# A change to a kernel

A Trainium2 kernel in raw Bass. Each change is traced through the code before it is run; then its result is given, and at the end why.

## The inputs

The reference program's inputs, by name, type and shape:

~~~text
x: float32 [64, 32, 256]
cond_2048: float32 [64, 256]
L0_cond_W_ih: float32 [256, 768]
L0_cond_W_hh: float32 [256, 768]
L0_cond_b_ih: float32 [768]
L0_cond_b_hh: float32 [768]
L0_attn_Wq: float32 [2048, 256]
L0_attn_Wk: float32 [2048, 256]
L0_attn_Wv: float32 [2048, 256]
L0_attn_Wo: float32 [256, 2048]
L0_attn_gq: float32 [128]
L0_attn_gk: float32 [128]
L0_cond2_b: float32 [256]
L0_ffn_w_gate: float32 [1024, 256]
L0_ffn_w_up: float32 [1024, 256]
L0_ffn_w_down: float32 [256, 1024]
L0_ffn_ln_weight: float32 [1024]
L1_cond_W_emb: float32 [256, 512]
L1_cond_b_emb: float32 [512]
L1_cond_g_norm: float32 [256]
L1_cond_W_qkv: float32 [256, 768]
L1_cond_g_q: float32 [16]
L1_cond_g_k: float32 [16]
L1_cond_W_out: float32 [256, 256]
L1_attn_gamma: float32 [256]
L1_attn_Wq: float32 [256, 2048]
L1_attn_Wkv: float32 [256, 256]
L1_attn_Wo: float32 [2048, 256]
L1_ffn_w_fc: float32 [1024, 256]
L1_ffn_w_proj: float32 [256, 1024]
~~~

## The kernel

This version passes the check below. Parts that the changes do not touch are left out, as marked.

~~~python
from contextlib import ExitStack
import numpy as np
import concourse.bass as bass
from concourse import mybir
F32 = mybir.dt.float32
BF16 = mybir.dt.bfloat16
I32 = mybir.dt.int32
ALU = mybir.AluOpType
ACT = mybir.ActivationFunctionType
AX = mybir.AxisListType
P = 128
B, T, D = 64, 32, 256
KD = D // P
H, HD = 16, 128
CD = 16
F = 1024
# ... lines 17 to 22 left out
NA = 8
BA = B // NA
TA = BA * T
GA = TA // P
HU = H // 2
# ... lines 28 to 34 left out
NBLK = 2 * F * D // BLK // P
# ... lines 36 to 49 left out
class Tally:
    def __init__(self, sem, per_trip):
        self.sem, self.per_trip, self.n = sem, per_trip, 0
# ... lines 53 to 58 left out
    def end_trip(self):
        assert self.n == self.per_trip, (self.sem, self.n, self.per_trip)
        self.n = 0
def layers(nc, io, out):
    with ExitStack() as ctx:
# ... lines 64 to 80 left out
        w_big = sb("w_big", [P, 4, KD * H * HD])
        gru_mem = sb("gru_mem", [P, H * CT])
        work = sb("work", [P, 13312])
        probs_t = sb("probs_t", [P, H, P])
        x_res = sb("x_res", [P, G, D])
# ... lines 86 to 91 left out
        fc_t = ffn_mem[:, 0:2 * F].rearrange("p (k n) -> p k n", k=KD)
# ... lines 93 to 96 left out
        psum = ctx.enter_context(nc.psum_tensor("psum", [P, 8, 512], F32))
        def bank(b):
            return psum[:, b, :]
# ... lines 100 to 112 left out
        w_ih = carve(gru_mem, KD * 3 * D).rearrange("p (k n) -> p k n", k=KD)
        w_hh = carve(gru_mem, KD * 3 * D).rearrange("p (k n) -> p k n", k=KD)
# ... lines 115 to 119 left out
        bias_rows = x_res[0:2].rearrange("p g d -> p (g d)")[:, 0:3 * D]
        bias_pick = stats[0:2, 0:3 * P].rearrange("p (j n) -> p j n", j=3)
        cand = probs_t[:, 0, :].rearrange("p (m b) -> p m b", m=2)
        w_emb = sb("w_emb", [P, KD * 2 * D])
        raw = gru_mem[:, 4096:6144], gru_mem[:, 6144:8192], work[:, 10752:12800]
        abs_sums = stats[:, 440:443]
        w5 = work[:, 0:NBLK * BLK]
        w5_tmp = work[:, 4096:4096 + 3 * 6 * PC].rearrange("p (u j n) -> p u j n", u=3, j=6)
# ... lines 128 to 141 left out
        hc = work[:, 0:512].rearrange("p (k n) -> p k n", k=KD)
        qk_raw = work[:, 512:4608].rearrange("p (g s n) -> p g s n", g=GA, s=2)
        v_tok = work[:, 4608:6656].rearrange("p (g n) -> p g n", g=GA)
        qk_t = work[:, 6656:8704].rearrange("p (u s h n) -> p u s h n", u=2, s=2, h=HT)
        sq = work[:, 8704:9728].rearrange("p (u n) -> p u n", u=2)
        att = work[:, 10240:10752].rearrange("p (e j) -> p e j", j=T)
        o_t = gru_mem[:, 0:H * TA].rearrange("p (h n) -> p h n", h=H)
# ... lines 149 to 153 left out
        x_t = work[:, 10752:11264].rearrange("p (k n) -> p k n", k=KD)
        y_t = work[:, 11264:11776].rearrange("p (k n) -> p k n", k=KD)
        y_tok = work[:, 11776:12288].rearrange("p (g n) -> p g n", g=GA)
        yq = work[:, 12288:12544].bitcast(BF16)
        yq_t = work[:, 12544:12800].bitcast(BF16).rearrange("p (k n) -> p k n", k=KD)
        sil = work[:, 12800:13312]
# ... lines 160 to 168 left out
        wo1 = w_all[:, 4096:8192].rearrange("p (h n) -> p h n", h=H)
# ... lines 170 to 172 left out
        o1_t = w_all[:, 11520:15616].rearrange("p (h n) -> p h n", h=H)
        y_buf = w_all[:, 15616:16128].rearrange("p (g n) -> p g n", g=GA)
        eye_pad = w_emb[:].rearrange("p (q n) -> p q n", q=4)
        square_junk = w_emb[:, 0:D]
        first_rows = work[:, 9216:9728].rearrange("p (g n) -> p g n", g=GA)
        x_c, x_r = x_in_buf, x1
        xn = work[:, 0:512].rearrange("p (g n) -> p g n", g=GA)
        xn_t = work[:, 512:1024].rearrange("p (k n) -> p k n", k=KD)
        c_qk = work[:, 1024:2048].rearrange("p (g n) -> p g n", g=GA)
        c_sq = work[:, 2048:3072].rearrange("p (g n) -> p g n", g=GA)
        c_pad = work[:, 3072:5120].rearrange("p (g e d) -> p g e d", g=GA, d=T)
        c_v = work[:, 5120:6144].rearrange("p (g h d) -> p g h d", g=GA, h=H)
        c_qk_t = work[:, 6144:7168].rearrange("p (s q n) -> p s q n", s=2, q=4)
        c_o = work[:, 7168:7680].rearrange("p (q n) -> p q n", q=4)
        c_att = work[:, 7680:8704].rearrange("p (g e j) -> p g e j", g=GA, j=T)
        x_ms, x_rms = stats[:, 0:GA], stats[:, 4:4 + GA]
        NC = GA * 2 * H
# ... lines 190 to 193 left out
        xl = work[:, 8704:9216].rearrange("p (g n) -> p g n", g=GA)
        xl_t = work[:, 9216:9728].rearrange("p (k n) -> p k n", k=KD)
        k_rot = work[:, 9728:10240].rearrange("p (s n) -> p s n", s=2)
        v1 = sb("v1", [P, GA, GB, HD])
        p1_t = work[:, 10496:11520].rearrange("p (g n) -> p g n", g=GA)
        r_att = work[:, 11520:12544].rearrange("p (g e j) -> p g e j", g=GA, j=T)
        q_cos = gru_mem[:, 0:4096].rearrange("p (h n) -> p h n", h=H)
        q_sin = gru_mem[:, 4096:8192].rearrange("p (h n) -> p h n", h=H)
        w5_back = gru_mem[:, 0:NBLK * BLK]
        x3_buf = work[:, 12544:13056].rearrange("p (g n) -> p g n", g=GA)
        h2_t = h_all[:, 0, 1:T + 1, :].rearrange("p t b -> p (t b)").rearrange("p (f n) -> p f n", f=KF)
        states = h_all[:, 1, 1:T + 1, :].rearrange("p t b -> p (t b)")
        x3_t = states[:, 0:512].rearrange("p (k n) -> p k n", k=KD)
        y3_t = states[:, 512:1024].rearrange("p (k n) -> p k n", k=KD)
# ... lines 208 to 240 left out
        wb_in, w_out_in, xc_in, xr_in, y_out = (sem(n) for n in ("wb_in", "w_out_in", "xc_in", "xr_in", "y_out"))
# ... lines 242 to 249 left out
        xl_turned, xlt_on, kv_sum, kr_on, v1_on, qh_sum, q_on, sc_sum, s1_on, z1_on, e1_on, p1_on, pv1_sum, o1_on, \
            wo1_sum, x3_on = \
            (tally(n, k) for n, k in (
                ("xl_turned", 1), ("xlt_on", 1), ("kv_sum", 2), ("kr_on", 1), ("v1_on", 1), ("qh_sum", H), ("q_on", H),
                ("sc_sum", GA), ("s1_on", GA), ("z1_on", GA), ("e1_on", GA), ("p1_on", GA), ("pv1_sum", BA),
                ("o1_on", BA), ("wo1_sum", GA), ("x3_on", GA)))
        x3_turned, xt2_on, conv2_on, fc_sum, relu_on, h2_on, pj_sum, y_on = \
            (tally(n, k) for n, k in (
                ("x3_turned", 1), ("xt2_on", 1), ("conv2_on", 2 * T), ("fc_sum", KF), ("relu_on", KF), ("h2_on", KF),
                ("pj_sum", 1), ("y_on", 1)))
        c_step, r_step = tally("c_step", 26), tally("r_step", 11)
# ... lines 261 to 266 stand in the diff
            return 0 if isinstance(c, int) and c == 0 else 6
        def rz(u):
            return psum[:, 2 * u, :].rearrange("p (m s b) -> p m s b", m=4, s=2)
        def nin(u):
            return psum[:, 2 * u + 1, 0:256].rearrange("p (m s b) -> p m s b", m=2, s=2)
        def nhid(u):
            return psum[:, 2 * u + 1, 256:512].rearrange("p (m s b) -> p m s b", m=2, s=2)
        @block.sync
        def _(sp):
# ... lines 276 to 307 left out
            sp.dma_start(x_c, out[:, GA:2 * GA, :]).then_inc(xc_in, 16)
# ... lines 309 to 313 left out
            sp.dma_start(x_r, out[:, 0:GA, :]).then_inc(xr_in, 16)
            def load_c(c):
                sp.wait_ge(xn_on.sem, c)
                sp.dma_start(x_c, out[:, bass.ds(c * GA, GA), :]).then_inc(xc_in, 16)
            def load_r(c):
                sp.wait_ge(x3_on.sem, c * GA)
                sp.dma_start(x_r, out[:, bass.ds(c * GA, GA), :]).then_inc(xr_in, 16)
            def store(c):
                sp.wait_ge(y_on.sem, c + 1)
                sp.dma_start(out[:, bass.ds(c * GA, GA), :], y_buf).then_inc(y_out, 16)
# ... lines 324 to 336 left out
        def _(pe):
# ... lines 338 to 385 left out
            def tile(j, index, parity, g, h0):
                if not (isinstance(index, int) and index < 2):
                    pe.wait_ge(proj_kept.sem, index - 1)
                for k in range(KD):
                    at = k * H * HD + h0 * HD
# ... lines 391 to 449 left out
            def down(c, g):
# ... lines 451 to 454 left out
                for f in range(KF):
                    mm = pe.matmul(bank(7)[:, 0:D], hq_t[:, f, :], down_q[:, f, :], start=(f == 0), stop=(f == KF - 1))
                mm.then_inc(down_sum.sem, 1)
            def turn_x1(c):
                pe.wait_ge(x1_on.sem, GA * c + GA)
                for k in range(KD):
                    for g in range(GA):
                        mm = pe.transpose(bank(7)[:, k * TA + g * P:k * TA + (g + 1) * P],
# ... lines 463 to 471 left out
            def turn_yq(c):
                pe.wait_ge(yq_on.sem, c + 1)
                for k in range(KD):
                    for g in range(GA):
                        mm = pe.transpose(bank_bf(7)[:, k * TA + g * P:k * TA + (g + 1) * P],
                                          yq[:, g * D + k * P:g * D + (k + 1) * P], ident_bf[:])
                mm.then_inc(yq_turned.sem, 1)
            def residual(c, groups):
                for g in groups:
                    for h in range(H):
                        mm = pe.matmul(bank(wo_bank(c) + g)[:, 0:D], o_t[:, h, g * P:(g + 1) * P],
                                       w_big[:, 3, h * D:(h + 1) * D], start=(h == 0), stop=(h == H - 1))
                    mm.then_inc(wo_sum.sem, 1)
            def chunk(i, attend, ffn, more):
                c = i - 1
                first = isinstance(i, int) and i == 0
# ... lines 488 to 493 left out
                if ffn:
                    pe.wait_ge(ot_on.sem, PAIRS * 2 * i)
                    if not (isinstance(c, int) and c == 0):
# ... lines 497 to 581 left out
            def cond_qk(g):
                for k in range(KD):
                    mm = pe.matmul(bank(5), xn_t[:, k, g * P:(g + 1) * P], w_qkv[:, k, 0:2 * D],
                                   start=(k == 0), stop=(k == KD - 1))
                mm.then_inc(cqkv_sum.sem, 1)
            def cond_v():
                for g in range(GA):
                    for k in range(KD):
                        mm = pe.matmul(bank(4)[:, g * D:(g + 1) * D], xn_t[:, k, g * P:(g + 1) * P],
                                       w_qkv[:, k, 2 * D:3 * D], start=(k == 0), stop=(k == KD - 1))
                mm.then_inc(cqkv_sum.sem, 1)
            def cond_turn(c, g):
# ... lines 594 to 596 left out
                for s in range(2):
                    for q in range(4):
                        mm = pe.transpose(bank(4 + s)[:, q * P:(q + 1) * P],
                                          c_pad[:, g, (s * H + 4 * q):(s * H + 4 * q + 4), :], ident[:])
# ... lines 601 to 619 left out
            def cond_project(c, g):
                pe.wait_ge(co_on.sem, GA * c + g + 1)
                for q in range(4):
                    mm = pe.matmul(bank(c_bank(c) + 1)[:, g * D:(g + 1) * D], c_o[:, q, :], w_out[:, q, :], start=(q == 0), stop=(q == 3))
                mm.then_inc(cw_sum.sem, 1)
            def q_heads(c, heads):
                for h in heads:
# ... lines 627 to 630 left out
                    elif h >= 4:
                        pe.wait_ge(q_on.sem, H * c + h - 3)
                    for k in range(KD):
                        mm = pe.matmul(bank((h + 2) % 4)[:, 0:TA], wq1[:, k, h * HD:(h + 1) * HD], xl_t[:, k, :],
                                       start=(k == 0), stop=(k == KD - 1))
                    mm.then_inc(qh_sum.sem, 1)
            def rot_scores(c, g):
                pe.wait_ge(q_on.sem, H * c + H)
# ... lines 639 to 652 left out
            def rot_project(c, g, heads):
                pe.wait_ge(o1_on.sem, BA * c + BA)
                for h in heads:
                    mm = pe.matmul(bank(2 + g)[:, 0:D], o1_t[:, h, g * P:(g + 1) * P], wo1[:, h, :],
                                   start=(h == 0), stop=(h == H - 1), skip_group_check=True)
                if heads[-1] == H - 1:
                    mm.then_inc(wo1_sum.sem, 1)
            def fc(c):
                for f in range(KF):
# ... lines 662 to 668 stand in the diff
                for k in range(KD):
# ... lines 670 to 675 stand in the diff
                    pe.wait_ge(cs_on.sem, 2 * GA * c)
                channels_first(bank(4), xn).then_inc(xn_turned.sem, 1)
            def chunk1(i, cond, rot, ffn, prep):
                ci, ni = i + 1, i - 1
                if rot:
                    pe.wait_ge(xl_on.sem, i + 1)
                    channels_first(bank(0), xl).then_inc(xl_turned.sem, 1)
                if cond:
# ... lines 684 to 692 stand in the diff
                        for k in range(KD):
                            mm = pe.matmul(bank(1)[:, j * TA:(j + 1) * TA], w_kv[:, k, j * HD:(j + 1) * HD], xl_t[:, k, :],
                                           start=(k == 0), stop=(k == KD - 1))
                    mm.then_inc(kv_sum.sem, 1)
                if cond:
                    pe.wait_ge(cqkv_kept.sem, 3 * ci + 1)
                    cond_qk(1)
                if rot:
# ... lines 701 to 706 left out
                if cond:
                    pe.wait_ge(cqkv_kept.sem, 3 * ci + 3)
                    cond_turn(ci, 0)
                if rot:
                    q_heads(i, (10, 11, 12))
                if cond:
                    cond_scores(ci, 0, 0)
                if rot:
                    q_heads(i, (13, 14, 15))
                if cond:
                    cond_scores(ci, 0, 1)
                if rot:
                    rot_scores(i, 0)
                    rot_scores(i, 1)
                if cond:
# ... lines 722 to 724 left out
                if rot:
                    rot_outputs(i, 0)
                    rot_outputs(i, 1)
                if cond:
                    cond_outputs(ci, 0)
                if rot:
                    rot_project(i, 0, range(0, 8))
                if cond:
                    cond_project(ci, 0)
                    cond_outputs(ci, 1)
                if rot:
                    rot_project(i, 0, range(8, H))
# ... lines 737 to 749 stand in the diff
                    for g in range(GA):
                        for f in range(KF):
                            mm = pe.matmul(bank(6)[:, g * D:(g + 1) * D], h2_t[:, f, g * P:(g + 1) * P], proj_t[:, f, :],
                                           start=(f == 0), stop=(f == KF - 1))
                    mm.then_inc(pj_sum.sem, 1)
            c = NA - 1
            turn_rows(0)
            pe.wait_ge(wb_in, 16 * 4)
# ... lines 758 to 772 left out
            pe.wait_ge(w_out_on.sem, 1)
            cond_outputs(0, 0)
            pe.wait_ge(yqt_on.sem, c + 1)
            gate_up(c, 0)
            cond_project(0, 0)
            cond_outputs(0, 1)
            gate_up(c, 1)
# ... lines 780 to 791 stand in the diff
            pe.wait_ge(x2_on.sem, NA * GA)
            chunk1(0, True, True, False, True)
            with pe.Fori(0, NA - 3) as last:
                chunk1(last + 1, True, True, True, True)
            chunk1(NA - 2, True, True, True, False)
            chunk1(NA - 1, False, True, True, False)
            chunk1(NA, False, False, True, False)
        @block.scalar
        def _(act):
# ... lines 801 to 803 left out
            def recurrence(quad, first, last):
                for step in range(4):
# ... lines 806 to 831 left out
                    if step == 3 and not last:
                        absolute(quad + 1, last=isinstance(quad, int) and quad == T // 4 - 2)
            def absolute(quad, last=False):
                act.wait_ge(w5_based.sem, quad + 1)
                if not (isinstance(quad, int) and quad == 0):
# ... lines 837 to 839 left out
                if last:
                    ins = act.activation(last_piece, w5[:, quad * PC:(quad + 1) * PC], ACT.Copy)
                ins.then_inc(shr_pre.sem, 1)
            def raised(quad, g, begin, end):
                if begin == 0:
                    if g == 0:
                        act.wait_ge(shr_pre.sem, quad + 1)
                    if not (isinstance(quad, int) and quad == 0):
# ... lines 848 to 851 left out
            def scaled(quad, g, begin, end):
                if begin == 0 and not (isinstance(quad, int) and quad == 0 and g < 2):
                    act.wait_ge(rest_pool.sem, quad * REST + (0, REST_END[0] - REST, REST_END[0])[g])
                for j, n in list(enumerate(GROUPS[g][BY_DVE[g]:]))[begin:end]:
                    act.activation(w5_scaled[g][j], w5_abs, ACT.Copy, scale=float(1.0 / SHRINKS[n]))\
# ... lines 857 to 869 left out
            const_on.raised_by(act.activation(ident_bf[:], ident[:], ACT.Copy))
            def keep_tile(dst, index, parity):
                act.wait_ge(proj_sum.sem, index + 1)
                act.activation(dst, bank(parity), ACT.Copy).then_inc(proj_kept.sem, 1)
# ... lines 874 to 886 left out
            def take_scores(unit, n):
                act.wait_ge(s_sum.sem, unit * PAIRS + n + 1)
                if not (isinstance(unit, int) and unit == 0) and n == 0:
                    act.wait_ge(p_on.sem, unit)
                for b in range(GB):
                    q = slice(b * T, (b + 1) * T)
                    src = bank(4 + n % 2)[q, :].rearrange("p (h j) -> p h j", h=HT)[:, :, b * T:(b + 1) * T]
                    ins = act.activation(att[q, n * HT:(n + 1) * HT, :], src, ACT.Copy)
                ins.then_inc(s_on.sem, 1)
            def keep_turned(unit, n):
# ... lines 897 to 899 left out
                act.activation(qk_t[:, n % 2, 0], bank(2), ACT.Copy)
                act.activation(qk_t[:, n % 2, 1], bank(3), ACT.Copy, scale=cols[:, GK0:GK0 + 1]).then_inc(t_on.sem, 1)
# ... lines 902 to 904 left out
            def keep_outputs(unit, u, tiles):
                for n in tiles:
# ... lines 907 to 909 left out
                    act.activation(o_t[:, h0:h0 + HT, g * P:(g + 1) * P],
                                   bank(4 + n % 2).rearrange("p (h n) -> p h n", h=HT), ACT.Copy).then_inc(ot_on.sem, 1)
# ... lines 912 to 922 left out
            def keep_hidden(c, g):
# ... lines 924 to 926 left out
                act.activation(hq_t.rearrange("p f n -> p (f n)"), bank_bf(6), ACT.Copy).then_inc(hqt_on.sem, 1)
            def keep_x1(c):
                act.wait_ge(x1_turned.sem, c + 1)
                act.activation(x_t.rearrange("p k n -> p (k n)"), bank(7), ACT.Copy).then_inc(xt_on.sem, 1)
            def keep_y(c):
                act.wait_ge(y_turned.sem, c + 1)
                act.activation(y_tok.rearrange("p g n -> p (g n)"), bank(6), ACT.Copy).then_inc(ytok_on.sem, 1)
            def keep_yq(c):
                act.wait_ge(yq_turned.sem, c + 1)
                act.activation(yq_t.rearrange("p k n -> p (k n)"), bank_bf(7)[:, 0:KD * TA], ACT.Copy)\
# ... lines 937 to 946 left out
            def chunk(i, attend, ffn, more):
                c = i - 1
                first = isinstance(i, int) and i == 0
# ... lines 950 to 1027 left out
            def keep_w5(tiles):
                for n in tiles:
                    act.wait_ge(w5_turned.sem, n + 1)
                    src = bank(2 + n % 2).rearrange("p (j n) -> p j n", j=4)
                    if n < 4:
                        dst = fc_t[:, :, 2 * n * P:(2 * n + 2) * P].rearrange("p k (o n) -> p o k n", o=2)
# ... lines 1034 to 1037 left out
                    w5_kept.raised_by(act.activation(dst, src, ACT.Copy))
            def row_squares(c):
                act.wait_ge(xc_in, 16 * c + 16)
                for g in range(GA):
                    if not (isinstance(c, int) and c == 0 and g == 0):
                        act.wait_ge(xs_on.sem, GA * c + g)
                    act.activation(square_junk, rows_of(c)[:, g, :], ACT.Square, accum_out=x_ms[:, g:g + 1]).then_inc(xs_on.sem, 1)
            def keep_cond_qk(c, g, n):
                act.wait_ge(cqkv_sum.sem, 3 * c + n)
                act.activation(c_qk[:, g, :], bank(5), ACT.Copy).then_inc(cqkv_kept.sem, 1)
            def keep_cond_v(c):
                act.wait_ge(cqkv_sum.sem, 3 * c + 2)
                for g in range(GA):
                    ins = act.activation(c_v[:, g, :, 0:CD], bank(4)[:, g * D:(g + 1) * D]
                                         .rearrange("p (h d) -> p h d", d=CD), ACT.Copy)
                ins.then_inc(cqkv_kept.sem, 1)
            def keep_cond_turned(c, g):
                act.wait_ge(cturned.sem, GA * c + g + 1)
                act.activation(c_qk_t[:, 0].rearrange("p q n -> p (q n)"), bank(4), ACT.Copy)
                act.activation(c_qk_t[:, 1].rearrange("p q n -> p (q n)"), bank(5), ACT.Copy).then_inc(ct_on.sem, 1)
            def take_cond_scores(c, g, half):
                act.wait_ge(cs_sum.sem, 2 * GA * c + 2 * g + half + 1)
                if half == 0 and not (isinstance(c, int) and c == 0):
                    act.wait_ge(cp_on.sem, GA * c - GA + g + 1)
                for b in range(GB):
                    q = slice(b * T, (b + 1) * T)
                    src = psum[q, 4:6, :].rearrange("p r (h j) -> p (r h) j", h=4)[:, :, b * T:(b + 1) * T]
                    ins = act.activation(c_att[q, g, 8 * half:8 * half + 8, :], src, ACT.Copy)
# ... lines 1066 to 1069 left out
            def keep_cond_outputs(c, g):
                act.wait_ge(cpv_sum.sem, GA * c + g + 1)
                if not (isinstance(c, int) and c == 0 and g == 0):
                    act.wait_ge(cw_sum.sem, GA * c + g)
                act.activation(c_o.rearrange("p q n -> p (q n)"), bank(c_bank(c)), ACT.Copy).then_inc(co_on.sem, 1)
            def rot_exps(c, g):
                act.wait_ge(z1_on.sem, GA * c + g + 1)
                act.activation(r_att[:, g], r_att[:, g], ACT.Exp).then_inc(e1_on.sem, 1)
            def keep_rot_outputs(c, g):
                if g == 0 and not (isinstance(c, int) and c == 0):
                    act.wait_ge(wo1_sum.sem, GA * c)
                for n in range(g * GB, (g + 1) * GB):
# ... lines 1082 to 1087 stand in the diff
                    if f >= 2:
                        act.wait_ge(h2_on.sem, KF * c + f - 1)
                    act.activation(relu[:, f % 2, :], bank(f % 2)[:, 0:TA], ACT.Relu).then_inc(relu_on.sem, 1)
            def chunk1(i, cond, rot, ffn, prep):
                ci, ni = i + 1, i - 1
                if rot:
                    act.wait_ge(xl_turned.sem, i + 1)
                    for k in range(KD):
                        ins = act.activation(xl_t[:, k, :], bank(0)[:, k * TA:(k + 1) * TA], ACT.Copy,
                                             scale=cols[:, GM0 + k:GM0 + k + 1])
                    ins.then_inc(xlt_on.sem, 1)
# ... lines 1099 to 1107 stand in the diff
                    act.wait_ge(kv_sum.sem, 2 * i + 2)
                    for b in range(GB):
                        q = slice(b * T, (b + 1) * T)
                        ins = act.activation(v1[q, :, b, :], bank(0)[q, 0:GA * HD].rearrange("p (g n) -> p g n", g=GA), ACT.Copy)
                    ins.then_inc(v1_on.sem, 1)
                if cond:
# ... lines 1114 to 1117 left out
                if rot:
                    rot_exps(i, 0)
                if cond:
                    take_cond_scores(ci, 1, 0)
                if rot:
                    rot_exps(i, 1)
                if cond:
                    take_cond_scores(ci, 1, 1)
                    cond_exps(ci, 0)
                if rot:
                    keep_rot_outputs(i, 0)
                    keep_rot_outputs(i, 1)
                if cond:
                    cond_exps(ci, 1)
                    keep_cond_outputs(ci, 0)
# ... lines 1133 to 1138 stand in the diff
            for n in range(QK_TILES):
                keep_qk(0, True, (n,))
                if n >= 2:
                    act.wait_ge(ss_on.sem, n - 1)
                act.wait_ge(proj_kept.sem, n + 1)
                part = qk_raw[:, n // 4, n // 2 % 2, n % 2 * 512:(n % 2 + 1) * 512]
# ... lines 1145 to 1189 left out
        def _(pool):
# ... lines 1191 to 1235 left out
            def times_scale(quad):
                piece = last_piece if isinstance(quad, int) and quad == PIECES - 1 else w5[:, bass.ds(quad * PC, PC)]
# ... lines 1238 to 1247 left out
            def squares(unit, tiles):
                for n in tiles:
                    g, j, half = n // 4, n // 2 % 2, n % 2
                    pool.wait_ge(proj_kept.sem, unit * TILES + n + 1)
                    if not (isinstance(unit, int) and unit == 0 and n < 2):
# ... lines 1253 to 1280 left out
            def norm_rms(c):
                pool.wait_ge(lv_on.sem, c + 1)
                pool.tensor_tensor(l_r, l_ms, minus_half[:, 0:GA], ALU.pow).then_inc(lr_on.sem, 1)
# ... lines 1284 to 1287 left out
            def chunk1(i, cond, rot, ffn, prep):
                if cond:
                    cond_squares(i + 1)
                if cond:
                    norm_rms(i + 1)
# ... lines 1293 to 1298 left out
            chunk(0, True, False, True)
            with pool.Fori(0, NA - 2) as last:
                chunk(last + 1, True, True, True)
            chunk(NA - 1, True, True, False)
            pool.wait_ge(pv_sum.sem, UNITS * PAIRS)
            pads_on.raised_by(pool.memset(c_pad, 0.0))
            pads_on.raised_by(pool.memset(c_v, 0.0))
# ... lines 1306 to 1314 stand in the diff
            chunk1(NA - 2, True, True, True, False)
            chunk1(NA - 1, False, True, True, False)
            chunk1(NA, False, False, True, False)
        @block.vector
        def _(dve):
            def link(ins, step=prep_step, trip=0, fill=None):
                step.raised_by(ins)
# ... lines 1322 to 1324 left out
            def conv(c, lags, x, y, in_on, halves, conv_on, bias):
                for lag in lags:
                    for k in range(KD):
                        tap = taps[:, k, B - 1 - lag:B - lag]
                        src = x[:, k, :].rearrange("p (b t) -> p b t", t=T)
                        dst = y[:, k, :].rearrange("p (b t) -> p b t", t=T)
                        if lag == 0:
                            if k < halves:
                                dve.wait_ge(in_on.sem, c * halves + k + 1)
                            ins = dve.tensor_scalar(dst, src, tap, bias[:, k:k + 1] if bias is not None else None,
                                                    ALU.mult, ALU.add if bias is not None else ALU.bypass)
                        else:
                            dve.wait_ge(conv_on.sem, 2 * T * c + KD * lag + k - 1)
                            ins = dve.scalar_tensor_tensor(dst[:, :, lag:], src[:, :, :T - lag], tap,
                                                           dst[:, :, lag:], ALU.mult, ALU.add)
                        ins.then_inc(conv_on.sem, 1)
            def rsqrt(link_up, y, x, tmp):
                link_up(dve.tensor_scalar(tmp.bitcast(I32), x.bitcast(I32), 1, None, ALU.logical_shift_right))
                link_up(dve.tensor_scalar(y.bitcast(I32), tmp.bitcast(I32), -1.0, float(0x5f3759df), ALU.mult, ALU.add))
                for _ in range(3):
                    link_up(dve.tensor_tensor(tmp, y, y, ALU.mult))
                    link_up(dve.scalar_tensor_tensor(tmp, tmp, -0.5, x, ALU.mult, ALU.mult))
                    link_up(dve.scalar_tensor_tensor(y, tmp, 1.5, y, ALU.add, ALU.mult))
# ... lines 1348 to 1352 left out
            def piece_in(quad):
# ... lines 1354 to 1356 left out
                if not (isinstance(quad, int) and quad == 0):
# ... lines 1358 to 1362 left out
                in_step.end_trip()
            def piece_out(quad):
                def slink(ins):
                    link(ins, out_step, quad)
                piece = last_piece if isinstance(quad, int) and quad == PIECES - 1 else w5[:, bass.ds(quad * PC, PC)]
# ... lines 1368 to 1372 left out
                slink(dve.scalar_tensor_tensor(pick, pick, 2.0, shrinks.unsqueeze(2).broadcast_to([P, NS, PB]),
                                               ALU.mult, ALU.add))
# ... lines 1375 to 1379 left out
                slink(dve.tensor_scalar(piece, piece, MAGIC, MAGIC, ALU.add, ALU.subtract))
                out_step.end_trip()
            def errors(quad, g):
                if not (isinstance(quad, int) and quad == PIECES - 1 and g == 2):
                    dve.wait_ge(sq_pool.sem, 3 * quad + g + 1)
                dve.wait_ge(sq_act.sem, 3 * quad + g + 1)
                dve.tensor_reduce(err[:, GROUPS[g][0]:GROUPS[g][-1] + 1, :].rearrange("p s b -> p (s b)"),
                                  blocks(w5_tmp[:, g, 0:len(GROUPS[g]), :].rearrange("p j n -> p (j n)")),
                                  AX.X, ALU.add).then_inc(shr_err.sem, 1)
            def round_off(quad, g):
# ... lines 1390 to 1393 left out
                last = isinstance(quad, int) and quad == PIECES - 1 and g == 2
                for j, n in enumerate(GROUPS[g][:None if last else BY_DVE[g]]):
                    tmp = w5_tmp[:, g, j, :]
                    ins = dve.scalar_tensor_tensor(tmp, w5_abs, -float(1.0 / SHRINKS[n]), tmp, ALU.mult, ALU.add)
                ins.then_inc(rest_dve.sem, 1)
            def recurrence(quad, first, last):
                for step in range(4):
# ... lines 1401 to 1406 left out
                    dve.scalar_tensor_tensor(cand, gates[:, 0:2], 1.0, nhid(u)[:, :, s, :], ALU.add, ALU.mult)\
                        .then_inc(cand_in.sem, 1)
                    dve.wait_ge(cand_in.sem, 2 * t + 1)
                    dve.scalar_tensor_tensor(cand, cand, 0.5, nin(u)[:, :, s, :], ALU.mult, ALU.add)\
                        .then_inc(cand_in.sem, 1)
                    dve.scalar_tensor_tensor(keep, gates[:, 2:4], 1.0, h_old, ALU.add, ALU.mult).then_inc(carry_on.sem, 1)
                    dve.tensor_scalar(fresh, gates[:, 2:4], -0.5, 0.5, ALU.mult, ALU.add).then_inc(carry_on.sem, 1)
# ... lines 1414 to 1419 left out
                    dve.scalar_tensor_tensor(h_new, keep, 0.5, fresh, ALU.mult, ALU.add).then_inc(h_on.sem, 1)
# ... lines 1421 to 1445 left out
            for m in range(4):
                src = bank(5)[:, m * B:(m + 1) * B]
                if m < KD:
                    link(dve.tensor_scalar(film[:, 0, m, :], src, cols[:, BE0 + m:BE0 + m + 1], 1.0, ALU.add, ALU.add))
                    film_on.raised_by(dve.tensor_scalar(film[:, 0, m, :], film[:, 0, m, :],
                                                        cols[:, GN0 + m:GN0 + m + 1], None, ALU.mult))
                else:
                    film_on.raised_by(dve.tensor_scalar(film[:, 1, m - KD, :], src, cols[:, BE0 + m:BE0 + m + 1], None,
                                                        ALU.add))
# ... lines 1455 to 1458 left out
            def ternary():
                dve.wait_ge(raw_sum_all.sem, 1)
                link(dve.tensor_scalar(cols[:, WM0:WM0 + 3], bank(7)[:, 0:3], 1.0 / (F * D), 1e-5, ALU.mult, ALU.max))
                link(dve.reciprocal(cols[:, WM0 + 3:WM0 + 6], cols[:, WM0:WM0 + 3]))
                for j, dst in enumerate((gate_q, up_q, down_q)):
                    link(dve.tensor_scalar(raw[j], raw[j], cols[:, WM0 + 3 + j:WM0 + 4 + j], MAGIC, ALU.mult, ALU.add))
                    link(dve.tensor_scalar(raw[j], raw[j], MAGIC, 1.0, ALU.subtract, ALU.min))
                    ternary_on.raised_by(dve.tensor_scalar(dst.rearrange("p a b -> p (a b)"), raw[j], -1.0, None, ALU.max))
            def sums(unit, tiles):
                for n in tiles:
# ... lines 1469 to 1471 left out
                    dve.tensor_reduce(qk_ms[:, at:at + HT], sq[:, n % 2, :].rearrange("p (h d) -> p h d", d=HD),
                                      AX.X, ALU.add).then_inc(ss_on.sem, 1)
            def inverse_rms(unit):
# ... lines 1475 to 1477 left out
                nlink(dve.tensor_scalar(qk_ms, qk_ms, 1.0 / HD, 1e-5, ALU.mult, ALU.add))
                rsqrt(nlink, qk_r, qk_ms, qk_tmp)
                norm_step.end_trip()
# ... lines 1481 to 1485 left out
            def soft_in(unit):
# ... lines 1487 to 1492 left out
                ulink(dve.tensor_tensor(att, att, mask.unsqueeze(1).broadcast_to([P, H, T]), ALU.add))
                ulink(dve.tensor_reduce(row_max, att, AX.X, ALU.max))
                dve.tensor_tensor(att, att, per_row(row_max, T), ALU.subtract).then_inc(z_on.sem, 1)
            def soft_out(unit, first):
# ... lines 1497 to 1499 left out
                ulink(dve.tensor_reduce(row_sum, att, AX.X, ALU.add))
                ulink(dve.reciprocal(row_sum, row_sum))
                ulink(dve.tensor_tensor(att, att, per_row(row_sum, T), ALU.mult))
                soft_step.end_trip()
# ... lines 1504 to 1511 left out
            def quantise_y(c, flink):
# ... lines 1513 to 1519 left out
                for g in range(GA):
                    ins = dve.tensor_scalar(y_tok[:, g, :], y_tok[:, g, :], y_scale[:, g:g + 1], MAGIC, ALU.mult, ALU.add)
# ... lines 1522 to 1539 left out
            def quantise_hidden(c, g, flink):
                dve.wait_ge(hss_on.sem, GA * c + g + 1)
                dve.tensor_scalar(h_ms, h_ss, 1.0 / F, 1e-6, ALU.mult, ALU.add).then_inc(hms_on.sem, 1)
# ... lines 1543 to 1549 left out
                flink(dve.tensor_scalar(hid_w, hid_w, h_f, MAGIC, ALU.mult, ALU.add))
# ... lines 1551 to 1553 left out
            def add_ffn(c, g):
                dve.wait_ge(down_sum.sem, GA * c + g + 1)
                dve.scalar_tensor_tensor(x1[:, g, :], bank(7)[:, 0:D], h_as[g], x1[:, g, :], ALU.mult, ALU.add)\
                    .then_inc(x2_on.sem, 1)
            def add_attention(c, g):
                dve.wait_ge(wo_sum.sem, GA * c + g + 1)
                dve.tensor_tensor(x1[:, g, :], bank(wo_bank(c) + g)[:, 0:D], x_in_buf[:, g, :], ALU.add).then_inc(x1_on.sem, 1)
            def chunk(i, attend, ffn, more):
                c = i - 1
                first = isinstance(i, int) and i == 0
# ... lines 1564 to 1578 left out
                if ffn:
                    dve.wait_ge(x_in, 16 * c + 16)
                    if not (isinstance(c, int) and c == 0):
# ... lines 1582 to 1584 left out
                    conv(c, range(T), x_t, y_t, xt_on, 1, conv_on, cols[:, B0:B0 + KD])
# ... lines 1586 to 1608 left out
                if attend and not more:
                    dve.wait_ge(w_out_in, 16 * 2)
                    w_out_on.raised_by(dve.tensor_tensor(w_out, w_out, eye_pad, ALU.add))
# ... lines 1612 to 1618 left out
                if ffn:
                    add_ffn(c, 1)
                    ffn_step.end_trip()
# ... lines 1622 to 1625 left out
            def normalise_rows(c):
                dve.wait_ge(xs_on.sem, GA * c + GA)
                dve.tensor_scalar(x_ms, x_ms, 1.0 / D, 1e-6, ALU.mult, ALU.add).then_inc(xms_on.sem, 1)
# ... lines 1629 to 1632 left out
            def film_rows(c, clink):
# ... lines 1634 to 1636 left out
                for j, op in ((0, ALU.mult), (1, ALU.add)):
                    for k in range(KD):
                        src = bank(4)[:, k * TA:(k + 1) * TA] if j == 0 else xn_t[:, k, :]
                        ins = dve.tensor_tensor(by_sequence(xn_t[:, k, :]), by_sequence(src), of_sequence(j, k), op)
                    if j == 0:
                        clink(ins)
                ins.then_inc(xnt_on.sem, 1)
            def cond_rms(c, clink):
                for g in range(GA):
                    dve.wait_ge(csq_on.sem, GA * c + g + 1)
                    dve.tensor_reduce(c_ms[:, 32 * g:32 * g + 32], c_sq[:, g, :].rearrange("p (e d) -> p e d", d=CD),
                                      AX.X, ALU.add).then_inc(css_on.sem, 1)
                dve.wait_ge(css_on.sem, GA * c + GA)
                clink(dve.tensor_scalar(c_ms, c_ms, 1.0 / CD, 1e-6, ALU.mult, ALU.add))
                rsqrt(clink, c_r, c_ms, c_tmp)
            def cond_norm(c, g, clink):
                part = c_qk[:, g, :].rearrange("p (e d) -> p e d", d=CD)
                clink(dve.tensor_tensor(c_pad[:, g, :, 0:CD], part, per_row(c_r[:, 32 * g:32 * g + 32], CD), ALU.mult))
                dve.tensor_tensor(c_pad[:, g, H:, 0:CD], c_pad[:, g, H:, 0:CD],
                                  gqk_row[:, 0:1, :].broadcast_to([P, H, CD]), ALU.mult).then_inc(cqn_on.sem, 1)
            def cond_soft_in(c, g, clink):
                dve.wait_ge(cs_on.sem, 2 * GA * c + 2 * g + 2)
                clink(dve.tensor_reduce(c_max, c_att[:, g], AX.X, ALU.max))
                dve.tensor_tensor(c_att[:, g], c_att[:, g], per_row(c_max, T), ALU.subtract).then_inc(cz_on.sem, 1)
            def cond_soft_out(c, g, clink):
                dve.wait_ge(ce_on.sem, GA * c + g + 1)
                clink(dve.tensor_reduce(c_sum, c_att[:, g], AX.X, ALU.add))
                clink(dve.reciprocal(c_sum, c_sum))
                clink(dve.tensor_tensor(c_att[:, g], c_att[:, g], per_row(c_sum, T), ALU.mult))
                if isinstance(c, int) and c == 0 and g == 0:
# ... lines 1667 to 1673 left out
            def layer_norm(c, clink):
                dve.wait_ge(cw_sum.sem, GA * c + GA)
                for g in range(GA):
                    ins = dve.bn_stats(l_bn[:, g, :], bank(c_bank(c) + 1)[:, g * D:(g + 1) * D])
                clink(ins)
                dve.tensor_tensor(l_mean, l_bn[:, :, 1], l_bn[:, :, 4], ALU.add)
                dve.tensor_tensor(l_var, l_bn[:, :, 2], l_bn[:, :, 5], ALU.add)
                clink(dve.tensor_tensor(l_d, l_bn[:, :, 1], l_bn[:, :, 4], ALU.subtract))
                dve.tensor_scalar(l_mean, l_mean, 0.5, None, ALU.mult)
                dve.tensor_scalar(l_var, l_var, 1.0 / D, 1e-5, ALU.mult, ALU.add)
                clink(dve.scalar_tensor_tensor(l_d, l_d, 0.25, l_d, ALU.mult, ALU.mult))
                dve.tensor_tensor(l_ms, l_var, l_d, ALU.add).then_inc(lv_on.sem, 1)
                dve.wait_ge(lr_on.sem, c + 1)
                for g in range(GA):
                    ins = dve.tensor_scalar(xl[:, g, :], bank(c_bank(c) + 1)[:, g * D:(g + 1) * D], l_mean[:, g:g + 1], l_r[:, g:g + 1],
                                            ALU.subtract, ALU.mult)
                ins.then_inc(xl_on.sem, 1)
            def turn_k(c, rlink):
                dve.wait_ge(kv_sum.sem, 2 * c + 1)
                for j, tabs in enumerate(((cos_k, sin_k2), (sin_k, cos_k2))):
                    for s in range(2):
                        ins = dve.tensor_tensor(by_sequence((k_rot, k_tmp)[j][:, s, :]),
                                                by_sequence(bank(1)[:, j * TA:(j + 1) * TA]),
                                                of_step(tabs[s], BA), ALU.mult)
                rlink(ins)
                dve.tensor_tensor(k_rot.rearrange("p s n -> p (s n)"), k_rot.rearrange("p s n -> p (s n)"),
                                  k_tmp.rearrange("p s n -> p (s n)"), ALU.add).then_inc(kr_on.sem, 1)
            def turn_q(c, heads):
                for h in heads:
                    dve.wait_ge(qh_sum.sem, H * c + h + 1)
                    src = by_sequence(bank((h + 2) % 4)[:, 0:TA])
# ... lines 1705 to 1708 left out
            def rot_soft_in(c, g, rlink):
                att1 = r_att[:, g]
                dve.wait_ge(sc_sum.sem, GA * c + g + 1)
                if not (isinstance(c, int) and c == 0):
# ... lines 1713 to 1715 left out
                rlink(dve.tensor_tensor(att1, att1, of_step(mask, H), ALU.add))
                rlink(dve.tensor_reduce(r_max, att1, AX.X, ALU.max))
                dve.tensor_tensor(att1, att1, per_row(r_max, T), ALU.subtract).then_inc(z1_on.sem, 1)
            def rot_soft_out(c, g, rlink):
                att1 = r_att[:, g]
                dve.wait_ge(e1_on.sem, GA * c + g + 1)
                rlink(dve.tensor_reduce(r_sum, att1, AX.X, ALU.add))
# ... lines 1723 to 1728 stand in the diff
                    link(ins, c_step, ci)
# ... lines 1730 to 1737 stand in the diff
                        next(heads, None)
                if rot:
                    turn_k(i, rlink)
                    turn_heads(1)
                if cond:
                    cond_rms(ci, lambda ins: link(ins, c_step, ci, heads))
                    cond_norm(ci, 0, clink)
                    turn_heads(1)
                    cond_norm(ci, 1, clink)
# ... lines 1747 to 1750 left out
                turn_heads(H)
                if rot:
# ... lines 1753 to 1755 left out
                if cond:
                    cond_soft_in(ci, 0, clink)
                if rot:
                    rot_soft_out(i, 1, rlink)
                if cond:
                    cond_soft_out(ci, 0, clink)
                    cond_soft_in(ci, 1, clink)
                conv2(range(4, 10))
                if cond:
                    cond_soft_out(ci, 1, clink)
                conv2(range(10, T))
                if cond:
                    layer_norm(ci, clink)
                    c_step.end_trip()
# ... lines 1770 to 1787 stand in the diff
            normalise_k(0)
            errors(PIECES - 1, 2)
            piece_out(PIECES - 1)
            chunk(0, True, False, True)
            with dve.Fori(0, NA - 2) as last:
                chunk(last + 1, True, True, True)
            chunk(NA - 1, True, True, False)
            def clink(ins):
                link(ins, c_step, 0)
            def flink(ins):
                link(ins, ffn_step, NA - 1)
            def conv1(lags):
                conv(NA - 1, lags, x_t, y_t, xt_on, 1, conv_on, cols[:, B0:B0 + KD])
            c = NA - 1
            film_rows(0, clink)
# ... lines 1803 to 1807 left out
            cond_rms(0, clink)
            dve.wait_ge(pads_on.sem, 4)
            cond_norm(0, 0, clink)
            cond_norm(0, 1, clink)
            conv1(range(8, T))
            cond_soft_in(0, 0, clink)
            quantise_y(c, flink)
            cond_soft_out(0, 0, clink)
            cond_soft_in(0, 1, clink)
            cond_soft_out(0, 1, clink)
# ... lines 1818 to 1829 stand in the diff
            ffn_step.end_trip()
            dve.wait_ge(w5_kept.sem, 8)
            chunk1(0, True, True, False, True)
            with dve.Fori(0, NA - 3) as last:
                chunk1(last + 1, True, True, True, True)
            chunk1(NA - 2, True, True, True, False)
            chunk1(NA - 1, False, True, True, False)
# ... lines 1837 to 1846 left out
def host_layouts(inp):
    a = {k: np.asarray(v) for k, v in inp.items()}
    x, cond = a["x"], a["cond_2048"]
# ... lines 1850 to 1857 left out
    def heads_padded(w):
        padded = np.zeros((4, T, 4, D), np.float32)
        padded[:, :CD] = w.reshape(4, 4, CD, D).transpose(1, 2, 0, 3)
        return np.ascontiguousarray(padded.reshape(P, 4, D))
# ... lines 1862 to 1864 left out
    return {
        "x_steps": np.ascontiguousarray(x.reshape(B, T, KD, P).transpose(3, 2, 1, 0)).reshape(P, KD, T * B),
        "x_tok": np.ascontiguousarray(x.reshape(NTRIP * G, P, D).transpose(1, 0, 2)),
        "condT": np.ascontiguousarray(cond.reshape(B, KD, P).transpose(2, 1, 0)),
# ... lines 1869 to 1894 left out
        "eye_pad": heads_padded(np.eye(D, dtype=np.float32)),
    }
def kernel(**inputs):
# ... lines 1898 to 1902 left out
    out = nc.dram_tensor("out", (P, NTRIP * G, D), F32, kind="ExternalOutput").ap()
    layers(nc, io, out)
    got = run_bass_kernel_spmd(nc, [arrays], core_ids=[0]).results[0]["out"]
    return np.ascontiguousarray(got.reshape(P, NTRIP * G, D).transpose(1, 0, 2)).reshape(B, T, D)
~~~

## The check

Each version is built for the chip and then run in the instruction-level simulator with its race detector on. The run must end, and the outputs must be finite and agree with the reference within bounds. A version can fail by a data race, a semaphore race, a deadlock, NaN or inf, wrong values, a read of memory that it has not written, or a refusal by the build. The simulator fills memory that was never written with NaN and refuses most reads of bytes that still belong to an earlier tile.

## Change 1, to the kernel above

~~~diff
--- before.py
+++ after.py
@@ -261,6 +261,10 @@
         block = ctx.enter_context(nc.Block())
         def rows_of(c):
             return first_rows if isinstance(c, int) and c == 0 else x_c
+        def ffn1(c):
+            if isinstance(c, int) and c == NA - 1:
+                return x_c, *(work[:, j * 512:(j + 1) * 512].rearrange("p (k n) -> p k n", k=KD) for j in range(2))
+            return x3_buf, x3_t, y3_t
         def wo_bank(c):
             return 0 if isinstance(c, int) and c == NA - 1 else 6
         def c_bank(c):
@@ -662,7 +666,7 @@
                     if f >= 2:
                         pe.wait_ge(relu_on.sem, KF * c + f - 1)
                     for k in range(KD):
-                        mm = pe.matmul(bank(f % 2)[:, 0:TA], fc_t[:, k, f * P:(f + 1) * P], y3_t[:, k, :],
+                        mm = pe.matmul(bank(f % 2)[:, 0:TA], fc_t[:, k, f * P:(f + 1) * P], ffn1(c)[2][:, k, :],
                                        start=(k == 0), stop=(k == KD - 1))
                     mm.then_inc(fc_sum.sem, 1)
             def channels_first(dst, src):
@@ -670,6 +674,9 @@
                     for g in range(GA):
                         mm = pe.transpose(dst[:, k * TA + g * P:k * TA + (g + 1) * P], src[:, g, k * P:(k + 1) * P], ident[:])
                 return mm
+            def turn_x3(c):
+                pe.wait_ge(x3_on.sem, GA * c + GA)
+                channels_first(bank(7), ffn1(c)[0]).then_inc(x3_turned.sem, 1)
             def turn_rows(c):
                 pe.wait_ge(xn_on.sem, c + 1)
                 if not (isinstance(c, int) and c == 0):
@@ -684,9 +691,8 @@
                     pe.wait_ge(xnt_on.sem, ci + 1)
                     cond_qk(0)
                     cond_v()
-                if ffn:
-                    pe.wait_ge(x3_on.sem, GA * ni + GA)
-                    channels_first(bank(7), x3_buf).then_inc(x3_turned.sem, 1)
+                if ffn and rot:
+                    turn_x3(ni)
                 if rot:
                     pe.wait_ge(xlt_on.sem, i + 1)
                     for j in range(2):
@@ -737,13 +743,15 @@
                 if cond:
                     cond_project(ci, 1)
                 if rot:
-                    rot_project(i, 1, range(0, 10))
+                    rot_project(i, 1, range(0, 10 if cond else H))
+                if rot and not cond:
+                    turn_x3(i)
                 if ffn:
                     pe.wait_ge(conv2_on.sem, 2 * T * ni + 2 * T)
                     fc(ni)
                 if prep:
                     turn_rows(i + 2)
-                if rot:
+                if rot and cond:
                     rot_project(i, 1, range(10, H))
                 if ffn:
                     pe.wait_ge(h2_on.sem, KF * ni + KF)
@@ -780,12 +788,12 @@
             cond_project(0, 1)
             gate_up(c, 2)
             gate_up(c, 3)
-            turn_rows(1)
             pe.wait_ge(w5_again, 16)
             turn_w5(range(0, 2))
             down_turn(c, 0)
             turn_w5(range(2, 4))
             down(c, 0)
+            turn_rows(1)
             down_turn(c, 1)
             down(c, 1)
             turn_w5(range(4, 8))
@@ -1082,6 +1090,9 @@
                     act.wait_ge(pv1_sum.sem, BA * c + n + 1)
                     act.activation(o1_t[:, :, n * T:(n + 1) * T], bank(2 + n % 2).rearrange("p (h i) -> p h i", h=H),
                                    ACT.Copy).then_inc(o1_on.sem, 1)
+            def keep_x3(c):
+                act.wait_ge(x3_turned.sem, c + 1)
+                act.activation(ffn1(c)[1].rearrange("p k n -> p (k n)"), bank(7), ACT.Copy).then_inc(xt2_on.sem, 1)
             def relus(c):
                 for f in range(KF):
                     act.wait_ge(fc_sum.sem, KF * c + f + 1)
@@ -1099,9 +1110,8 @@
                 if cond:
                     keep_cond_qk(ci, 0, 1)
                     keep_cond_v(ci)
-                if ffn:
-                    act.wait_ge(x3_turned.sem, ni + 1)
-                    act.activation(x3_t.rearrange("p k n -> p (k n)"), bank(7), ACT.Copy).then_inc(xt2_on.sem, 1)
+                if ffn and rot:
+                    keep_x3(ni)
                 if cond:
                     keep_cond_qk(ci, 1, 3)
                 if rot:
@@ -1133,6 +1143,8 @@
                     keep_cond_outputs(ci, 1)
                 if prep:
                     row_squares(i + 2)
+                if rot and not cond:
+                    keep_x3(i)
                 if ffn:
                     relus(ni)
             act.wait_ge(shr_err.sem, 3 * PIECES - 1)
@@ -1306,9 +1318,9 @@
             pads_on.raised_by(pool.memset(v1[:], 0.0))
             cond_squares(0)
             hidden_rms(NA - 1, 0)
-            norm_rms(0)
             row_rms(1)
             hidden_rms(NA - 1, 1)
+            norm_rms(0)
             chunk1(0, True, True, False, True)
             with pool.Fori(0, NA - 3) as last:
                 chunk1(last + 1, True, True, True, True)
@@ -1723,6 +1735,12 @@
                 rlink(dve.reciprocal(r_sum, r_sum))
                 rlink(dve.tensor_tensor(att1, att1, per_row(r_sum, T), ALU.mult))
                 dve.transpose(p1_t[:, g, :], att1.rearrange("p e j -> p (e j)")).then_inc(p1_on.sem, 1)
+            def add_attention1(c):
+                dve.wait_ge(xr_in, 16 * c + 16)
+                for g in range(GA):
+                    dve.wait_ge(wo1_sum.sem, GA * c + g + 1)
+                    dve.tensor_tensor(ffn1(c)[0][:, g, :], bank(2 + g)[:, 0:D], x_r[:, g, :], ALU.add)\
+                        .then_inc(x3_on.sem, 1)
             def chunk1(i, cond, rot, ffn, prep):
                 ci, ni = i + 1, i - 1
                 def clink(ins):
@@ -1730,8 +1748,8 @@
                 def rlink(ins):
                     link(ins, r_step, i)
                 def conv2(lags):
-                    if ffn:
-                        conv(ni, lags, x3_t, y3_t, xt2_on, 1, conv2_on, None)
+                    if ffn and rot:
+                        conv(ni, lags, *ffn1(ni)[1:], xt2_on, 1, conv2_on, None)
                 heads = turn_q(i, range(H)) if rot else iter(())
                 def turn_heads(n):
                     for _ in range(2 * n):
@@ -1770,18 +1788,19 @@
                 if prep:
                     normalise_rows(i + 2)
                     film_rows(i + 2, lambda ins: link(ins, c_step, i + 2))
+                if rot and not cond:
+                    add_attention1(i)
+                    conv(i, range(T), *ffn1(i)[1:], xt2_on, 1, conv2_on, None)
                 if ffn:
                     dve.wait_ge(y_out, 16 * ni + 16)
                     dve.wait_ge(pj_sum.sem, ni + 1)
-                    dve.tensor_tensor(y_buf.rearrange("p g n -> p (g n)"), bank(6), x3_buf.rearrange("p g n -> p (g n)"),
-                                      ALU.add).then_inc(y_on.sem, 1)
-                if rot:
-                    dve.wait_ge(xr_in, 16 * i + 16)
+                    dve.tensor_tensor(y_buf.rearrange("p g n -> p (g n)"), bank(6),
+                                      ffn1(ni)[0].rearrange("p g n -> p (g n)"), ALU.add).then_inc(y_on.sem, 1)
+                if rot and cond:
                     if ffn:
                         dve.wait_ge(y_on.sem, ni + 1)
-                    for g in range(GA):
-                        dve.wait_ge(wo1_sum.sem, GA * i + g + 1)
-                        dve.tensor_tensor(x3_buf[:, g, :], bank(2 + g)[:, 0:D], x_r[:, g, :], ALU.add).then_inc(x3_on.sem, 1)
+                    add_attention1(i)
+                if rot:
                     r_step.end_trip()
             sums(0, range(QK_TILES))
             inverse_rms(0)
@@ -1818,12 +1837,12 @@
             hidden(c, 0, (0, 1))
             weigh(c, 0)
             quantise_hidden(c, 0, flink)
-            layer_norm(0, clink)
-            c_step.end_trip()
             hidden(c, 1, (0, 1))
             weigh(c, 1)
             normalise_rows(1)
             quantise_hidden(c, 1, flink)
+            layer_norm(0, clink)
+            c_step.end_trip()
             film_rows(1, lambda ins: link(ins, c_step, 1))
             add_ffn(c, 0)
             add_ffn(c, 1)
~~~

### Trace

1. The diff, hunk by hunk.
   - `ffn1(c)`: for the integer `NA - 1 = 7`, x3 is in `x_c`, x3_t in `work[:, 0:512]` and y3_t in `work[:, 512:1024]`. Otherwise the old buffers are used.
   - `fc` reads `ffn1(c)[2]`.
   - `turn_x3(c)` waits x3_on, writes bank 7 and raises x3_turned.
   - PE `chunk1`: the early turn only when `ffn and rot`. With `rot and not cond`, all 16 heads are projected, then `turn_x3(i)` comes before `fc(ni)`.
   - PE tail: `turn_rows(1)` moves behind `down(c, 0)`.
   - ACT: `keep_x3` early when `ffn and rot`, and again before `relus` when `rot and not cond`.
   - Pool: `norm_rms(0)` moves behind `row_rms(1)` and `hidden_rms(NA - 1, 1)`.
   - DVE: `add_attention1`. In chunk1(7) it and a whole conv for 7 come before the y addition for 6. `conv2` runs only with `ffn and rot`.
   - DVE tail: `layer_norm(0)` moves behind the second `quantise_hidden`.

2. Aliases of `ffn1(7)`. `x_c` was last read by `row_squares(7)` and `normalise_rows(7)`, run as `i + 2` in chunk1(5), the last trip of `Fori(0, NA - 3)`. DVE waited xs_on there, so ACT's read is over before DVE writes `x_c` in chunk1(7). `work[:, 0:512]` is `xn`, read by `turn_rows(7)` in chunk1(5). `work[:, 512:1024]` is `xn_t`, read by PE in chunk1(6). ACT writes `work[:, 0:512]` only after x3_turned = 8, raised by a later PE instruction. DVE writes `work[:, 512:1024]` after xt2_on = 8. Both overwrites are ordered, and each new buffer is written before it is read.

3. Could chunk1(7) deadlock? PE finishes `rot_project(7, 1, range(0, 16))`, giving wo1_sum = 16, then waits `x3_on >= 2*7+2 = 16`. DVE has finished conv2 of 6, waits wo1_sum 15 and 16, and raises x3_on to 16. It needs xr_in >= 128; `load_r(7)` waits x3_on >= 14, from chunk1(6). PE turns, ACT's `keep_x3(7)` meets x3_turned = 8, and DVE's conv meets xt2_on = 8. ACT reaches this before `relus(6)`, and PE reaches `fc(6)` after the turn. The queues agree; no cycle.

4. Counts. conv2_on: conv of 6 ends at 448, conv of 7 runs from 449 to 512. `fc(6)` waits 2*32*6+64 = 448 and `fc(7)` waits 512. One engine makes all increments, in order. x3_turned, xt2_on and x3_on still grow by 1, 1 and 2 per chunk. r_step still ends only with `rot`; `add_attention1` makes no links. These close.

5. Bank 7 in chunk1(7): `turn_x3(6)` wrote it and `keep_x3(6)` read it. The second turn waits x3_on = 16, which DVE raises after conv2 of 6, which waited xt2_on = 7. So ACT's read is over. No cond work uses bank 7 there.

6. The tail. Pool's new order is hidden_rms 0, row_rms 1, hidden_rms 1, norm_rms 0. DVE asks in the order quantise_hidden 0, normalise_rows 1, quantise_hidden 1, layer_norm 0: the same. PE's `turn_rows(1)` needs xn_on = 2, which precedes `film_rows(1)` on DVE, and `add_ffn(c, 0)` follows `film_rows`. `down(c, 0)` needs neither, and a `down(c, 1)` held for `add_ffn(c, 0)` comes after `turn_rows(1)` on PE. `layer_norm(0)` reads bank 1 later than before; the printed writers between are banks 2 and 3 (`turn_w5`), 4 (`turn_rows`), 6 (`down_turn`) and 7 (`down`). The banks of `gate_up` and the place of the `l_*` statistics are left out. In c_step, layer_norm's links still precede those of `film_rows(1)`. No fault shows.

7. What ordering did the removed arrangement carry? Before, x3 of chunk c was written only after `dve.wait_ge(y_on.sem, ni + 1)`, thus after the y addition for c-1. Then x3_on, turn, conv, `fc(c)` and the projection into bank 6 all followed that addition. For c = 7, `add_attention1(7)` and its conv now precede that addition, and the y_on wait is under `rot and cond`. Which accesses relied on this chain?
   - x3_buf: x3 of 7 goes to `x_c`, so y for 6 still reads an untouched `x3_buf`. Closed.
   - h2_t: h2 of 7 follows relu, which follows `fc(7)` on PE, after the projection of 6 in PE's queue. The Trainium skill's TensorE page states that matmuls start and complete in program order, so those reads are done. Closed.
   - bank 6: DVE reads it for y of 6, and PE writes it in the projection of 7. This stays open for the next step.

8. Bank 6 with numbers. At the end of chunk1(7) DVE does conv of 7 (conv2_on = 512), then waits `y_out >= 16*6+16 = 112` and `pj_sum >= 7`, then reads `bank(6)` into `y_buf`. PE raises pj_sum to 7 and enters chunk1(8) with cond, rot and prep false. It runs `pe.wait_ge(conv2_on.sem, 512)`, already met by an increment before the y addition; `fc(7)`, whose only waits are relu_on; `pe.wait_ge(h2_on.sem, KF*7+KF)`; then `pe.matmul(bank(6)[:, g * D:(g + 1) * D], ..., start=(f == 0), ...)`. No y_on wait is printed between.

9. Can h2_on or relu_on bring DVE's read into the order? `relus(7)` on ACT waits only fc_sum and h2_on. The raiser of h2_on is in left-out lines; the printed DVE lines after the convolutions do not raise it, and four left-out Pool lines stand just before Pool's `chunk1`, room for a loop with one wait and one product. A y_on wait there would have been redundant before, since the old chain gave the order. On the printed lines nothing makes PE's projection of 7 wait for DVE's read of 6. The DVE read may also be held on y_out while a store drains, as PE proceeds.

10. Weight of that pair. The access is a VectorE read and a TensorE write of the same bank 6, all quadrants, same bytes. The Trainium skill's PSUM page says such overlap is not arbitrated, raises `PSUM_COLLISION` and returns wrong data, and asks for a semaphore guard by bank. Timing may usually put the read first, since `fc(7)` and the squares take long, but an order by timing is not an ordering, and the race detector is on.

11. Weighing. The moved buffers, the semaphore counts and the new queue order hold. The one open pair is DVE's y addition for chunk 6 reading bank 6 against PE's projection for chunk 7 writing it, since the new early conv severs the old chain. The forecast is a data race on PSUM bank 6; what could still save the version is an unseen wait in h2_on's producer.

Verdict before the run: it fails with a data race (chance of passing: 12 in 100).

### Result

The version failed with a data race.

~~~text
PsumBankConflict: PSUM bank conflict (core 0): PE WRITE(psum) and the earlier DVE READ(psum) both use PSUM bank 6, partitions 0-31, and nothing orders them: the earlier instruction is DVE instruction #3120 and engine PE is only synchronized with DVE instructions through #3119.
Prior Instruction I-8468 : DVE TensorTensor wait:S[pj_sum]>=7 out=[dt.float32@w_big_set+15616:[[16384, 128], [1, 512]]] in=[dt.float32@psum_set+3072:[[4096, 128], [1, 512]], dt.float32@work_set+12544:[[13312, 128], [1, 512]]] op=AluOpType.add  update:S[y_on]++1
Current Instruction I-2914 :  PE Matmult wait:S[h2_on]>=64 out=[dt.float32@psum_set+3072:[[4096, 128], [1, 256]]] in=[dt.float32@ffn_mem_set+2048:[[4096, 128], [1, 256]], dt.float32@h_all_set+64:[[4224, 128], [1, 128]]] start_tensor_calc=True stop_tensor_calc=False tile_size=(128, 128) tile_position=(0, 0) 
~~~

## Trying a fix

Steps 8 and 9 found it: psum+3072 is bank 6 (6*512), the DVE add behind `pj_sum`>=7 is y of chunk 6, and the Matmult behind `h2_on`>=64 (KF*7+KF, KF = 8) is the projection of chunk 7. PE must wait for that add's `y_on` increment.

~~~diff
--- before.py
+++ after.py
@@ -755,4 +755,6 @@
                     rot_project(i, 1, range(10, H))
                 if ffn:
+                    if not rot:
+                        pe.wait_ge(y_on.sem, ni)
                     pe.wait_ge(h2_on.sem, KF * ni + KF)
                     for g in range(GA):
~~~

In `chunk1(NA, ...)` PE now waits y_on >= 7, which the add for chunk 6 raises, before it writes bank 6. That add needs pj_sum 7, raised earlier by PE, and y_out 112, so no cycle appears. The increment to 8 follows pj_sum 8 and thus the wait. Earlier chunks keep their order through `add_attention1`. The remaining risk is a fault in the last chunk that this stop hid; the moved buffers look ordered. Chance of passing: 90 in 100.

The patched version passed the check.

The run confirms that PE's `y_on` wait closes the reported pair and that no further fault shows in the simulator; the patched version was not run on a chip. It cures the fault and adds only the order the shared bank needs. Given up is any overlap of chunk 7's projection with chunk 6's y addition, and so with the `y_out` wait before it. The moved buffers and early conv stay.

## Why change 1 failed

The rule that decides the case: accesses by two different engines to one PSUM bank in the same 32-partition quadrant, here a TensorE write and a VectorE read, need an order made by semaphores. Before the change, `dve.wait_ge(y_on.sem, ni + 1)` stood ahead of every x3 write that followed a y addition. The next chunk's turn, conv, `fc` and projection therefore came after that addition. In `chunk1(7)` the change runs `add_attention1(7)` and its conv before the y addition for chunk 6, so no wait ahead of the projection for chunk 7 covers that addition.

The Trainium skill's PSUM page says such overlap is not arbitrated, raises `PSUM_COLLISION` and returns wrong data, so on a chip the result could be wrong if the two overlap, and also if the write comes first, since both use the same bytes; whether or how often either would happen was not measured.

The trace in hindsight. Steps 7 and 8 decided it, and they hold: they asked which accesses relied on the old y_on chain, left bank 6 open, and followed it into chunk1(8).

Step 9 rested on left-out lines for the producer of h2_on. The result settles that doubt, since no order from the y addition reaches PE through it. Step 6 also rested on left-out lines, for the banks of `gate_up` and the place of the `l_*` statistics. The patched version passes with those parts unchanged.

To carry over. When a change moves work ahead of a wait, list every buffer and PSUM bank that the old wait ordered only through a chain, and check that each is still ordered, by a wait of its own or by another chain; giving one buffer a new home does not protect the bank that shared the chain.
